# A change to a kernel

A Trainium2 kernel in raw Bass. Each change is traced through the code before it is run; then its result is given, and at the end why.

## The inputs

From the reference program:

~~~python
kernel_name = 'mk_gps_d2_gnn_r16_cf0e25'
~~~

The reference program's inputs, by name, type and shape:

~~~text
x: float32 [3125, 256]
src: int32 [100000]
dst: int32 [100000]
edge_weight: float32 [100000]
L0_gnn_eps: float32 [1]
L0_gnn_W1: float32 [256, 512]
L0_gnn_b1: float32 [512]
L0_gnn_W2: float32 [512, 256]
L0_gnn_b2: float32 [256]
L0_gnn_gamma: float32 [256]
L0_gnn_beta: float32 [256]
L0_mix_t: float32 [4]
L0_mix_w_qkv: float32 [256, 384]
L0_mix_mem_kv: float32 [2, 4, 32, 4]
L0_mix_w_out: float32 [128, 256]
L0_mix_b_out: float32 [256]
L0_mix_g_out: float32 [256]
L0_mix_g_pre: float32 [256]
L0_ffn_Wg: float32 [8, 256]
L0_ffn_bg: float32 [8]
L0_ffn_W1: float32 [8, 1024, 256]
L0_ffn_b1: float32 [8, 1024]
L0_ffn_W2: float32 [8, 256, 1024]
L0_ffn_b2: float32 [8, 256]
L1_gnn_W1: float32 [256, 256]
L1_gnn_b1: float32 [256]
L1_gnn_W2: float32 [256, 256]
L1_gnn_b2: float32 [256]
L1_mix_w_qkv: float32 [1536, 256]
L1_mix_w_out: float32 [256, 512]
L1_mix_b_out: float32 [256]
L1_ffn_Wr: float32 [256, 8]
L1_ffn_W1s: float32 [256, 1024]
L1_ffn_b1s: float32 [1024]
L1_ffn_W2s: float32 [1024, 256]
L1_ffn_b2s: float32 [256]
L1_ffn_W1p: float32 [8, 256, 1024]
L1_ffn_b1p: float32 [8, 1024]
L1_ffn_W2p: float32 [8, 1024, 256]
L1_ffn_b2p: float32 [8, 256]
~~~

## The kernel

This version passes the check below. Parts that the changes do not touch are left out, as marked.

~~~python
from contextlib import ExitStack
import concourse.bass as bass
from concourse import mybir
F32 = mybir.dt.float32
I32 = mybir.dt.int32
BF16 = mybir.dt.bfloat16
F32R = mybir.dt.float32r
ALU = mybir.AluOpType
ACT = mybir.ActivationFunctionType
AX = mybir.AxisListType.X
AXY = mybir.AxisListType.XY
N = 3125
D = 256
T = 25
G = 7
NP = T * 128
# ... lines 17 to 28 left out
NSLOT = 32
# ... lines 30 to 57 left out
def program(nc, ctx, a, out):
    at, sems = {}, {}
    def S(name):
        if name not in sems:
            sems[name] = ctx.enter_context(nc.semaphore(name))
        return sems[name]
# ... lines 64 to 78 left out
    XT = sb("XT", [128, 2, NP])
# ... lines 80 to 126 left out
    B = [b[:, :] for b in bankt]
# ... lines 128 to 150 left out
    def keys(t, o):
        return t[:, o:o + WINDOWS].bitcast(BF16).rearrange("p (w two) -> p w two", two=2)
    lo2, key2 = keys(DR, 1600), keys(DR, 0)
# ... lines 154 to 318 left out
    def keys_act(e):
        for f in range(FILLS):
            e.wait_ge(S("keyT"), f + 1)
            e.copy(lo2[:, windows_of(f), :], twice(fill_of(f))).then_inc(S("lo16"), 1)
# ... lines 323 to 335 left out
    def highs_act(e, f):
        e.wait_ge(S("keyT"), 2 * FILLS + f + 1)
        e.copy(parts2[f][:, :, 0, :], twice(part_of(f))).then_inc(S("lo16"), 1)
    def dve_step(f, k):
        return FILLS + 4 * (f // 2) + 2 * k + f % 2 + 1
    def act_step(f, k):
        return FILLS + 6 * (f // 2) + 2 * k + f % 2 + 1
    def rest_of(f):
        o = windows_of(f)
        return left[f][:, 0:o.stop - o.start]
    def first_rest_dve(e, f):
        e.wait_ge(S("lo16"), act_step(f, 0))
        e.tensor_tensor(rest_of(f), part_of(f), parts2[f][:, :, 0, 0], ALU.subtract).then_inc(S("key16"), 1)
    def mids_act(e, f):
        e.wait_ge(S("key16"), dve_step(f, 0))
        e.copy(parts2[f][:, :, 1, :], twice(rest_of(f))).then_inc(S("lo16"), 1)
    def second_rest_dve(e, f):
        e.wait_ge(S("lo16"), act_step(f, 1))
        e.tensor_tensor(rest_of(f), rest_of(f), parts2[f][:, :, 1, 0], ALU.subtract).then_inc(S("key16"), 1)
    def lows_act(e, f):
        e.wait_ge(S("key16"), dve_step(f, 1))
        e.copy(parts2[f][:, :, 2, :], twice(rest_of(f))).then_inc(S("lo16"), 1)
    st6 = small[:, 100:250].rearrange("p (t k) -> p t k", k=6)
    mv = small[:, 250:300].rearrange("p (t k) -> p t k", k=2)
    rstd = small[:, 300:325]
    nbias = small[:, 350:375]
    PAIRS = (T + 1) // 2
    def pair(p):
        return 2 * p, min(2, T - 2 * p)
    def add_pe(e, k, p, ready):
        t0, n = pair(p)
        ready(t0, n)
        if p >= 2:
            e.wait_ge(S("xadd"), PAIRS * (k // 2) + p - 1)
        for j in range(n):
            for c in range(2):
                t = e.transpose(B[4 + p % 2][:, j * D + c * 128:j * D + (c + 1) * 128],
                                (XT, H)[k // 2][:, c, (t0 + j) * 128:(t0 + j + 1) * 128], ident)
        t.then_inc(S("addT"), 1)
    def add_dve(e, k, p):
        t0, n = pair(p)
        e.wait_ge(S("addT"), PAIRS * (k // 2) + p + 1)
        e.tensor_tensor(X[:, t0:t0 + n, :], X[:, t0:t0 + n, :],
                        B[4 + p % 2][:, 0:n * D].rearrange("p (t d) -> p t d", d=D), ALU.add).then_inc(S("xadd"), 1)
        e.wait_ge(S("xadd"), PAIRS * (k // 2) + p + 1)
    def normed(k, g):
        return (2 * T + G) * k + 2 * (normed_tiles(k, g)[-1] + 1) + g + 1
    def statistics_dve(e, k, g, ready):
        ts = normed_tiles(k, g)
        n = normed(k, g) - 1 - 2 * len(ts)
        for t in ts:
            ready(t)
            e.bn_stats(st6[:, t, :], X[:, t, :]).then_inc(S("norm"), 1)
        for j, t in enumerate(ts):
            e.wait_ge(S("norm"), n + j + 1)
            e.bn_aggr(mv[:, t, :], st6[:, t, :]).then_inc(S("norm"), 1)
        e.wait_ge(S("norm"), n + 2 * len(ts))
    def norm_dve(e, k, ready, spare=None):
        for g in range(G):
            ts, i = normed_tiles(k, g), G * k + g + 1
            o = slice(ts[0], ts[-1] + 1)
            statistics_dve(e, k, g, ready)
            e.tensor_scalar(rstd[:, o], mv[:, o, 1], 1.0, 1e-5, ALU.mult, ALU.add).then_inc(S("var"), 1)
            e.wait_ge(S("std"), i)
            e.reciprocal(rstd[:, o], rstd[:, o]).then_inc(S("norm"), 1)
            e.wait_ge(S("norm"), normed(k, g))
            e.scalar_tensor_tensor(nbias[:, o], mv[:, o, 0], -1.0, rstd[:, o], ALU.mult, ALU.mult).then_inc(S("nb"), 1)
            if g:
                turn_dve(e, k, g - 1)
            if spare is not None:
                spare(g)
        turn_dve(e, k, G - 1)
    def norm_act(e, k, spare=None):
        for g in range(G):
            ts, i = normed_tiles(k, g), G * k + g + 1
            o = slice(ts[0], ts[-1] + 1)
            e.wait_ge(S("var"), i)
            e.sqrt(rstd[:, o], rstd[:, o]).then_inc(S("std"), 1)
            e.wait_ge(S("nb"), i)
            for t in ts:
                e.activation(XN[:, t, :], X[:, t, :], ACT.Identity, scale=rstd[:, t:t + 1],
                             bias=nbias[:, t:t + 1]).then_inc(S("xn"), 1)
            if g:
                turn_act(e, k, g - 1)
# ... lines 420 to 429 stand in the diff
                if c == 0:
                    e.wait_ge(S("xn"), T * k + t + 1)
                m = e.transpose(bk[:, j * 128:(j + 1) * 128], XN[:, t, c * 128:(c + 1) * 128], ident)
            m.then_inc(S("xT"), 1)
    BOTH = {1: (3, 4, 5, 6)}
# ... lines 435 to 450 stand in the diff
        for t in normed_tiles(k, g):
            for c in range(2):
                m = e.matmul(B[7][:, t * 8:t * 8 + 128].rearrange("p (r k) -> p r k", k=8), XT[:, c, t * 128:(t + 1) * 128],
                             wg[k // 2][:, c, :].unsqueeze(1).to_broadcast([128, 16, 8]),
                             start=(c == 0), stop=(c == 1), skip_group_check=True)
        if g == G - 1:
            m.then_inc(S("score"), 1)
    def warm_pe(e, bank, n):
        for _ in range(n):
            e.matmul(B[bank][:, 0:128], ident, tri, start=True, stop=True)
    def norm_pe(e, k, ready=None):
        for g in range(G):
            if ready is not None:
                for p in range(2 * g, min(2 * g + 2, PAIRS)):
                    add_pe(e, k, p, ready)
# ... lines 466 to 472 stand in the diff
        if ready is not None:
            scores_pe(e, k, G - 2)
            scores_pe(e, k, G - 1)
    def x_added(e, k):
        def ready(t):
            if t == 0 and k == 1:
                e.wait_ge(S("x_re"), 80)
            if t % 2 == 0:
                add_dve(e, k, t // 2)
        return ready
    def x_back(e):
        def ready(t):
            if t in BACK:
                e.wait_ge(S(f"sp{BACK.index(t)}"), 16)
        return ready
    class Group:
        def __init__(self, wide, base, space, n):
            self.wide, self.base, self.space, self.n = wide, base, space, n
        def rows_of_blocks(self, k):
            o = self.base + k * self.space
            return self.wide[:, o:o + (128 + k) * self.n].rearrange("p (t c) -> p t c", c=128 + k)
        def q(self):
            return self.rows_of_blocks(0)
        def k(self, n):
            return self.rows_of_blocks(1)[:, 0:n, 0:128]
        def one(self):
            return self.rows_of_blocks(2)[:, :, 128:129]
        def tile(self, i, k):
            o = self.base + k * self.space + (128 + k) * i
            return self.wide[:, o:o + 128 + (k == 2)]
        def qkv(self, i):
            o, s = self.base + 128 * i, self.space + i
            return self.wide[:, o:o + 3 * s].rearrange("p (k c) -> p k c", c=s)[:, :, 0:128]
    wide_r1 = nc.alloc_sbuf_tensor_at("wide_r1", [128, 4096], F32, offset=at["R1"])
    sections = [Group(wide_wb, 0, 2838, 22), Group(wide_r1, 2048, 388, 3)]
    QT = [sections[t // 22].tile(t % 22, 0) for t in range(T)]
    KT = [sections[t // 22].tile(t % 22, 1) for t in range(T)]
    VT = [sections[t // 22].tile(t % 22, 2) for t in range(T)]
    groups = [(sections[0].q()[:, 0:11, :], sections[0].k(22)[:, 0:11, :], 0, 11),
              (sections[0].q()[:, 11:22, :], sections[0].k(22)[:, 11:22, :], 11, 11),
              (sections[1].q(), sections[1].k(3), 22, 3)]
    sd = small[:, 300:350].rearrange("p (k t) -> p k t", k=2)
    rs = small[:, 832:857]
    grow = small[:, 325:350]
    qm, qd = small[:, 375:475], small[:, 475:575]
    km, kb, kmore = small[:, 575:703], small[:, 704:832], small[:, 100:228]
    k2 = small[:, 904:906]
    s2, r2 = small[:, 906:931], small[:, 931:956]
    cwo = yob[1][:, 0, :]
    qt = [SC[:, i, :] for i in range(2)]
    junk = [yob[0][:, 0, :], yob[0][:, 1, :], yob[1][:, 1, :], SC[:, 2, 0:D]]
    LENGTHS = {2: slice(0, 12), 4: slice(12, 20), 6: slice(20, T)}
    M0P_KMAX, M0P_KALL, M0P_CTX, M0P_MASKED, M0P_CWO = range(5)
    M0A_PLACES, M0A_KEXP, M0A_MEM = WG - COUNTED, WG - COUNTED + 1, WG - COUNTED + 5
    M0V_W, M0V_RS, M0V_GROW, M0V_REL, M0V_KMAX, M0V_DIAG, M0V_KSUB, M0V_MEM, M0V_MASKED, M0V_CTX, M0V_CWO = (
        0, 2, 5, 6, 7, 8, 9, 13, 14, 15, 16)
    HEAD_SCALE = 32 ** -0.5
    def rows_of(t):
        return 128 if t < T - 1 else LAST
    def full_of(t0, n):
        return n if t0 + n < T else n - 1
    def qk_bank(t):
        return B[4 + t % 4]
    def out_bank(t):
        return B[2 + 2 * (t // 4 % 2) + t % 4 // 2]
    def out_of(t):
        return out_bank(t)[:, t % 2 * D:(t % 2 + 1) * D]
    def tiles_evacuated(g):
        return range(4 * (g - 2), T if g == G - 1 else 4 * (g - 1)) if g >= 2 else range(0)
    def first_norm_dve(e, c):
        for g in range(G):
            ts, i = tiles_of(g), g + 1
            o = slice(ts[0], ts[-1] + 1)
            if g == 0:
                e.wait_ge(S("x_in0"), 16)
                e.wait_ge(S("set"), 4)
            if g == 3:
                e.wait_ge(S("x_in1"), 32)
            statistics_dve(e, 0, g, lambda t: None)
            c.add(e.tensor_scalar(sd[:, 1, o], mv[:, o, 1], 1.0, None, ALU.mult))
# ... lines 553 to 615 left out
    def first_products_pe(e, g):
        if g == 0:
            e.wait_ge(S("mix0_dve"), M0V_W + 2)
        e.wait_ge(S("xt0"), g + 1)
        e.wait_ge(S("xt1"), g + 1)
        for t in tiles_of(g):
            if t >= 4:
                e.wait_ge(S("qkv"), t - 3)
            e.matmul(qk_bank(t)[:, 0:384], XT[:, 0, t * 128:(t + 1) * 128], gw[:, 0, :], start=True, stop=False)
            e.matmul(qk_bank(t)[:, 0:384], XT[:, 1, t * 128:(t + 1) * 128], gw[:, 1, :], start=False, stop=True).then_inc(S("qk"), 1)
    def mix0_pe(e):
# ... lines 627 to 630 left out
        warm_pe(e, 2, 24)
# ... lines 632 to 644 left out
        for j in range(G + 1):
            if j < G:
# ... lines 647 to 651 left out
                for k, t in enumerate(tiles_of(j)):
# ... lines 653 to 661 left out
    def outs_pe(e, j):
# ... lines 663 to 665 left out
        for k, t in enumerate(tiles_of(j)):
# ... lines 667 to 677 left out
    def mix0_act(e):
# ... lines 679 to 684 left out
        for i, (_, k, t0, n) in enumerate(groups):
# ... lines 686 to 694 left out
        for j in range(G + 1):
            if j < G:
# ... lines 697 to 700 left out
                e.copy(qt[j % 2][:, 0:n], B[j % 2][:, 0:n]).then_inc(S("qt"), 1)
# ... lines 702 to 852 left out
    def hots_pe(e, n):
# ... lines 854 to 856 left out
        for w in octets(n):
            bk = B[w % 4]
# ... lines 859 to 864 left out
            for q in range(4):
# ... lines 866 to 868 left out
                e.matmul(bk[:, o:o + 2 * KEYS], lo, key[:, 0:2 * KEYS], start=(q == 0), stop=False, skip_group_check=True)
                for p in (2, 3):
                    m = e.matmul(bk[:, o + KEYS:o + 2 * KEYS], lo, key[:, p * KEYS:(p + 1) * KEYS],
                                 start=False, stop=(q == 3 and p == 3), skip_group_check=True)
            m.then_inc(S("win"), 1)
    def hots_act(e, n):
        for w in octets(n):
# ... lines 876 to 885 left out
            for i, (to, name) in enumerate(((CNT, "cev"), (AWB, "wev"))):
                e.copy(to[b % 2][:, :, 8 * j:8 * j + 8].rearrange("p h (q r) -> p q h r", r=2), bank[:, :, i]).then_inc(S(name), 1)
# ... lines 888 to 906 left out
    def sums_pe(e, b, i):
        bk = B[4 + b % 2]
# ... lines 909 to 915 left out
        for h in range(T * i // 8, T * (i + 1) // 8):
            for x in (xnh, xnl):
                m = e.matmul(bk[:, 0:D], CNT[b % 2][:, h, :], x[:, h * D:(h + 1) * D],
# ... lines 919 to 921 left out
    def sums_act(e, b):
# ... lines 923 to 925 left out
        e.copy(sums[b % 2], B[4 + b % 2][:, 0:D]).then_inc(S("sev"), 1)
# ... lines 927 to 931 left out
    def sums_dve(e, b):
        n = columns_of(b)
        to = XT[:, :, 128 * b:128 * b + n]
# ... lines 935 to 943 left out
    def layer1_pe(e, q, hc):
# ... lines 945 to 953 left out
        for c in range(2):
            m = e.matmul(B[6 + hc // 2][:, hc % 2 * 256:hc % 2 * 256 + w], w1[:, c, hc * 128:(hc + 1) * 128], XT[:, c, o],
# ... lines 956 to 973 left out
    def layer2_act(e, q):
# ... lines 975 to 977 left out
        for c in range(2):
            e.activation(XT[:, c, o], B[6][:, c * 256:c * 256 + w], ACT.Identity, bias=b2c[:, c:c + 1]).then_inc(S("lay"), 1)
    def stats_dve(e, q):
        o = pair_cols(q)
        e.wait_ge(S("lay"), 6 * q + 6)
        for c in range(2):
            e.bn_stats(bst[:, c, q, :], XT[:, c, o.start:min(N, o.stop)]).then_inc(S("bst"), 1)
# ... lines 985 to 989 left out
    def layers_pe(e, b, i):
        for part, (later, at) in enumerate(PARTS_AT):
# ... lines 992 to 1004 left out
    def count_act(e):
        highs_act(e, 2)
        for b in range(T + 6):
            for i in range(8):
                if has_batch(b, i):
                    hots_act(e, 8 * b + i)
                if b == 0 and 1 <= i < 6:
                    if i == 1:
                        e.wait_ge(S("fold"), 2 * WG)
                    e.copy(xnh[:, fifth(i - 1)], xn_all[:, fifth(i - 1)]).then_inc(S("xnh"), 1)
# ... lines 1015 to 1028 left out
    def count_dve(e, d):
# ... lines 1030 to 1061 left out
        for j in range(SHARED_BANDS):
            h = XT[:, 1, fives(j)]
# ... lines 1064 to 1067 left out
    def count_pool(e):
# ... lines 1069 to 1073 left out
        with e.Else():
# ... lines 1075 to 1079 left out
            e.tensor_scalar(XT[:, :, :], XT[:, :, :], epsc, None, ALU.mult).then_inc(S("xts"), 1)
            e.wait_ge(S("xts"), 3)
            with e.Fori(0, EDGES) as i:
                s, d = ends(e, i)
                for c in range(2):
                    e.dma_start(XT[:, c, bass.ds(d, 1)], XD[bass.ds(s, 1), c * 128:(c + 1) * 128].rearrange("o p -> p o"),
# ... lines 1086 to 1128 left out
    def band_act(e, j):
        for c in range(1 if j < SHARED_BANDS else 2):
            h = XT[:, c, fives(j)]
# ... lines 1132 to 1197 left out
    def route_act(e, L):
# ... lines 1199 to 1216 left out
        e.copy(r.probT, B[7][0:2 * T + 1, 384:512]).then_inc(S("probs"), 1)
# ... lines 1218 to 1425 left out
    wbr2, xtr, drr = rounded("WB", 2 * PC, P1 + P2), rounded("XT", 2 * PC), rounded("DR", PC)
    r1r, war, scr = rounded("R1", 2 * PC), rounded("wa", PC), rounded("SC", 4 * TS)
    xt_all = XT[:, :, :].rearrange("p c n -> p (c n)")
# ... lines 1429 to 1469 left out
    def load_sp(e, L, half, u, i):
# ... lines 1471 to 1474 left out
        for k, (f, t) in enumerate(span[half]):
# ... lines 1476 to 1511 left out
    def parts_act(e, L, half, u, pieces=(0, 1)):
# ... lines 1513 to 1515 left out
        for k in pieces:
            e.wait_ge(S(f"raw{half}{k}"), 16 * (u + 1))
            if k == 0 and last is not None:
# ... lines 1519 to 1521 left out
                else:
                    e.wait_ge(S("yd"), last + 1)
            e.copy(h[:, k * HID:(k + 1) * HID], wraw[half][k][:, 0:HID]).then_inc(name, 1)
        if 1 not in pieces:
            return
        e.copy(b, wraw[half][1][:, HID:]).then_inc(name, 1)
# ... lines 1528 to 1539 left out
    def scale_act(e, L, i):
# ... lines 1541 to 1543 left out
        e.wait_ge(S("yd"), f + 1)
# ... lines 1545 to 1583 left out
    def turned_act(e, L, i):
# ... lines 1585 to 1588 left out
        e.copy(xh_, B[4]).then_inc(S("xs"), 1)
# ... lines 1590 to 1603 left out
    def second_dve(e, L, i):
# ... lines 1605 to 1610 left out
        e.tensor_tensor(yob[s % 2][:, :, :], B[5 + f % 2].rearrange("p (s d) -> p s d", s=2),
                        b2.unsqueeze(1).to_broadcast([128, 2, D]), ALU.add).then_inc(S("yd"), 1)
# ... lines 1613 to 1639 left out
    def out_dve(e, L, i):
        if_used(e, L, i, lambda: second_dve(e, L, i), lambda: owed(e, "yd", tile_of(L, i), 1))
    def first_pe(e, L, f, u, w):
# ... lines 1643 to 1645 left out
        for hp in range(4):
            if f:
                e.wait_ge(S("act1"), 4 * (f - 1) + hp + 1)
            for q in range(2):
                hc = 2 * hp + q
                for c in range(2):
                    for n, (p, x) in enumerate(((wh, xh_), (wh, xl_), (wl, xh_))):
# ... lines 1653 to 1655 left out
    def second_pe(e, L, f, u, w):
# ... lines 1657 to 1660 left out
        if f >= 2:
            e.wait_ge(S("yd"), f - 1)
        bk = B[5 + f % 2]
        for s in range(w // 128):
            for hc in range(8):
                for n, (x, p) in enumerate(((hh, wh), (hh, wl), (hl, wh))):
                    m = e.matmul(bk[:, s * D:(s + 1) * D], x[:, hc * w + s * 128:hc * w + (s + 1) * 128],
# ... lines 1668 to 1680 left out
    def slots_pe(e, L):
        turned_pe(e, L, 0)
        for i in range(NSLOT):
# ... lines 1684 to 1695 left out
            if i == 0 and L == 0:
                warm_pe(e, 5, 10)
# ... lines 1698 to 1766 left out
    def shared_x(i):
        return XT[:, :, i * TS:i * TS + shared_w(i)]
    def shared_dve(e, i):
# ... lines 1770 to 1778 left out
        e.tensor_tensor(xv, xv, b2.unsqueeze(1).to_broadcast([128, n, D]), ALU.add).then_inc(S("yd"), 1)
    def shared_sp(e, i):
        n = shared_w(i) // 128
        e.wait_ge(S("yd"), NSLOT + i + 1)
# ... lines 1783 to 1813 left out
    xth, xtl = (v.rearrange("p (c n) -> p c n", c=2) for v in (hr_[:, :], XNr[:, :]))
    kvh, kvl = (piece(wbr2, i).rearrange("p (c n) -> p c n", c=2) for i in range(2))
# ... lines 1816 to 1828 left out
    def key_bank(t):
        return B[t % 4]
    def value_bank(t):
        return B[4 + t % 3]
    def cols_of(g):
        return slice(g * 512, min((g + 1) * 512, NP))
    def key_weights_act(e):
        e.wait_ge(S("centred"), 2)
        for c in range(2):
            e.copy(kvh[:, c], wkv[:, c]).then_inc(S("high1"), 1)
    def key_weights_dve(e):
        for i in range(2):
            e.wait_ge(S("high1"), 0 + i + 1)
            e.tensor_tensor(kvl[:, i], wkv[:, i], kvh[:, i].bitcast(F32), ALU.subtract).then_inc(S("low1"), 1)
    def split_act(e, g):
        e.wait_ge(S("xt0"), 2 * G + g + 1)
        e.wait_ge(S("xt1"), 2 * G + g + 1)
        for c in range(2):
            e.copy(xth[:, c, cols_of(g)], XT[:, c, cols_of(g)]).then_inc(S("high1"), 1)
    def split_dve(e, g):
        for k in range(2):
            e.wait_ge(S("high1"), 2 + 2 * g + k + 1)
            e.tensor_tensor(xtl[:, k, cols_of(g)], XT[:, k, cols_of(g)], xth[:, k, cols_of(g)].bitcast(F32),
                            ALU.subtract).then_inc(S("low1"), 1)
    def mix1_act(e):
        for t in range(T + 2):
            if t >= 2:
                _, g8 = norms_of(t - 2)
                e.wait_ge(S("kvnorm"), t - 1)
                e.sqrt(g8, g8).then_inc(S("kvroot"), 1)
            if t >= T:
                continue
            sq = sqbuf[t % 2]
            if t >= 2:
                e.wait_ge(S("kvsum"), t - 1)
            for c2, bk in enumerate((key_bank(t), value_bank(t))):
                e.wait_ge(S("kvm"), 2 * t + c2 + 1)
                e.activation(sq[:, c2 * 512:(c2 + 1) * 512], bk, ACT.Square).then_inc(S("kvsq"), 1)
            if t >= 4:
                e.wait_ge(S("dots"), t - 3)
            e.copy(kvbuf[t % 4][:, 512:1024], value_bank(t)).then_inc(S("vals"), 1)
            if t % 4 == 0 and t + 4 < T:
                split_act(e, t // 4 + 1)
    def mix1_dve(e, c):
        for t in range(T + 2):
            if t >= 2:
                _, g8 = norms_of(t - 2)
                e.wait_ge(S("kvroot"), t - 1)
                c.add(e.reciprocal(g8, g8))
                if t >= 6:
                    e.wait_ge(S("dots"), t - 5)
                c.wait()
                e.tensor_tensor(kvbuf[(t - 2) % 4][:, 0:512].rearrange("p (g d) -> p g d", d=64),
                                key_bank(t - 2).rearrange("p (g d) -> p g d", d=64),
                                g8.unsqueeze(2).to_broadcast([128, 8, 64]), ALU.mult).then_inc(S("keys"), 1)
            if t >= T:
                continue
            v16, g8 = norms_of(t)
            if t >= 4:
                e.wait_ge(S("keys"), t - 3)
            e.wait_ge(S("kvsq"), 2 * t + 2)
            e.tensor_reduce(v16, sqbuf[t % 2].rearrange("p (g d) -> p g d", d=64), AX, ALU.add).then_inc(S("kvsum"), 1)
            e.wait_ge(S("kvsum"), t + 1)
            c.add(e.tensor_scalar(v16, v16, 1.0 / 64, 1e-5, ALU.mult, ALU.add))
            c.wait()
            e.tensor_tensor(g8, v16[:, 0:8], v16[:, 8:16], ALU.mult).then_inc(S("kvnorm"), 1)
            if t % 4 == 0 and t + 4 < T:
                split_dve(e, t // 4 + 1)
        for t in range(3):
            project_low(e, 0, t)
        e.wait_ge(S("dots"), T)
        e.scalar_tensor_tensor(bd, dt4, 1.0 / N, mask64.unsqueeze(1).to_broadcast([128, 4, 128]),
                               ALU.mult, ALU.mult).then_inc(S("mixed_dve"), 1)
        for t in range(3, 5):
            project_low(e, 0, t)
        for i in range(2):
            e.wait_ge(S("mixed_pe"), MIXP_RJ + i + 1)
            e.tensor_copy(rj[:, 2 * i:2 * i + 2, :], B[RJ_BANKS[i]].rearrange("p (j n) -> p j n", j=2)).then_inc(S("mixed_dve"), 1)
        for t in range(5, 8):
            project_low(e, 0, t)
        e.wait_ge(S("mixed_pe"), MIXP_MW + 1)
        e.tensor_copy(mw, B[MW_BANK].rearrange("p (c n) -> p c n", c=2)).then_inc(S("mixed_dve"), 1)
        biases_dve(e, c)
        for t in range(8, T):
            project_low(e, 0, t)
        for t in range(T):
            e.wait_ge(S("mixed_pe"), MIXP_OUT + t + 1)
            e.tensor_tensor(X[:, t, :], X[:, t, :], out_bank1(t)[:, 0:D], ALU.add).then_inc(S("mixed_dve"), 1)
            e.wait_ge(S("mixed_dve"), MIXV_OUT + 2 * (t + 1) - 1)
# ... lines 1918 to 1928 stand in the diff
                for j in range(4):
                    m = e.matmul(dt4[:, j, :], kb_[0:r, 512 + j * 128:512 + (j + 1) * 128], kb_[0:r, j * 128:(j + 1) * 128],
                                 start=(t == 3 and j == 0), stop=(t == T + 2), skip_group_check=True)
                m.then_inc(S("dots"), 1)
# ... lines 1933 to 1950 stand in the diff
        e.wait_ge(S("w_o"), 32)
        for j in range(4):
            m = e.matmul(B[RJ_BANKS[j // 2]][:, j % 2 * D:(j % 2 + 1) * D], bd[:, j, :], wo1[:, j, :],
                         start=(j % 2 == 0), stop=(j % 2 == 1), skip_group_check=True)
            if j % 2:
                m.then_inc(S("mixed_pe"), 1)
        for t in range(5, 8):
            project_tile_pe(e, 0, t)
        e.wait_ge(S("mixed_dve"), MIXV_RJ + 2)
        for c in range(2):
            for j in range(4):
                m = e.matmul(B[MW_BANK][:, c * D:(c + 1) * D], wq[:, j, c * 128:(c + 1) * 128], rj[:, j, :],
                             start=(c == 0 and j == 0), stop=(j == 3), skip_group_check=True)
        m.then_inc(S("mixed_pe"), 1)
        for t in range(8, T):
            project_tile_pe(e, 0, t)
        e.wait_ge(S("mixed_dve"), MIXV_MW + 1)
        for t in range(T):
            if t >= 3:
                e.wait_ge(S("mixed_dve"), MIXV_OUT + 2 * (t - 2) - 1)
            bk = out_bank1(t)
            e.matmul(bk[:, 0:D], XT[:, 0, t * 128:(t + 1) * 128], mw[:, 0, :], start=True, stop=False)
            e.matmul(bk[:, 0:D], XT[:, 1, t * 128:(t + 1) * 128], mw[:, 1, :], start=False, stop=True).then_inc(S("mixed_pe"), 1)
    b9 = small[:, 964:968].rearrange("p (k c) -> p k c", k=2)
    wbr = rounded("wb_", D)
    lows = ([war[:, i * D:(i + 1) * D] for i in range(4)] + [r1r[:, i * D:(i + 1) * D] for i in range(16)]
            + [war[:, i * D:(i + 1) * D] for i in range(4, 8)] + [wbr[:, :]])
    highs = [XNr[:, t * D:(t + 1) * D] for t in range(T)]
    cs = [SC[:, i, 0:PW] for i in range(2)]
    NW = PB * T
    def conv_source(k):
        return (XT, H)[k]
    def convolved_to(n):
        return 2 * min((n + PW - 1) // PW, PB)
    def last_in(p):
        return max(g for g in range(PB) if g % 4 == p)
    def project_tile_pe(e, k, t):
        src, bk = conv_source(k), project_bank(k, t)
        if k:
            if t >= 6:
                e.wait_ge(S("lows"), T * k + t - 5)
            else:
                e.wait_ge(S("cfree"), 2 * last_in(t // 2) + 2)
            e.wait_ge(S("conv"), convolved_to((t + 1) * 128))
        elif t >= 5:
            e.wait_ge(S("lows"), t - 4)
        elif t < 3:
            e.wait_ge(S("vals"), T - 2 + t)
        for c in range(2):
            m = e.matmul(bk[:, 0:D], src[:, c, t * 128:(t + 1) * 128], gc[k][:, c, :], start=(c == 0), stop=(c == 1))
        m.then_inc(S("proj"), 1)
    def project_act(e, k):
        e.wait_ge(S("dinv"), 1)
        for t in range(T):
            e.wait_ge(S("proj"), T * k + t + 1)
            e.activation(highs[t], project_bank(k, t)[:, 0:D], ACT.Copy, scale=dcol[:, t:t + 1]).then_inc(S("highs"), 1)
    def project_low(e, k, t):
        if t == 0:
            e.wait_ge(S("dinv"), 1)
        e.wait_ge(S("highs"), T * k + t + 1)
        e.scalar_tensor_tensor(lows[t], project_bank(k, t)[:, 0:D], dcol[:, t:t + 1], highs[t].bitcast(F32),
                               ALU.mult, ALU.subtract).then_inc(S("lows"), 1)
    def split_w(m):
        return SPLIT[m % PR][:, 0:PW], SPLIT[m % PR][:, PW:2 * PW]
    def weights_landed(m):
        return 16 * (m // PR + 1)
    def conv_sp(e, k):
        if k == 0:
            wait_aw(e)
            e.wait_ge(S("fill"), 16 * NF)
            e.wait_ge(S("settled"), 1)
        for n in range(NW):
            m = NW * k + n
            band, st = divmod(n, T)
            if m >= PR:
                e.wait_ge(S("wlow"), m - PR + 1)
            e.dma_start(RAW[m % PR], AW[st * 128:(st + 1) * 128, band * PW:(band + 1) * PW]).then_inc(S(f"ab{m % PR}"), 16)
            if k and band and st == T - 1:
                last_rows_sp(e, band - 1)
    def own_columns(n):
# ... lines 2031 to 2047 left out
    def weight_high(e, m):
# ... lines 2049 to 2053 left out
        e.copy(split_w(m)[0], RAW[m % PR]).then_inc(S("whigh"), 1)
# ... lines 2055 to 2096 left out
    def conv_pe(e, k):
        for band in range(PB):
# ... lines 2099 to 2104 left out
            for st in range(T):
# ... lines 2106 to 2110 left out
                for c in range(2):
                    o = slice(c * 128, (c + 1) * 128)
                    for i, (x, y) in enumerate(((highs, ah), (highs, al), (lows, ah))):
# ... lines 2114 to 2139 left out
    def last_add_pe(e, g):
        ts = normed_tiles(3, g)
        e.wait_ge(S("conv"), 2 * PB + 2 * (g + 1))
        if g:
            e.wait_ge(S("xadd"), PAIRS + g)
            e.wait_ge(S("xt1"), G * 3 + g)
        for j, t in enumerate(ts):
# ... lines 2147 to 2150 left out
    def last_turn_pe(e, g):
        ts = normed_tiles(3, g)
        e.wait_ge(S("xn"), T * 3 + ts[-1] + 1)
        e.wait_ge(S("xadd"), PAIRS + g + 1)
        if g:
            e.wait_ge(S("xt0"), G * 3 + g)
        for c in range(2):
            for j, t in enumerate(ts):
                m = e.transpose(B[turn_banks(g)[c]][:, j * 128:(j + 1) * 128], staged(t)[:, c * 128:(c + 1) * 128], ident)
            m.then_inc(S("xT"), 1)
    def last_scores_pe(e, g):
        e.wait_ge(S("xt0"), G * 3 + g + 1)
        e.wait_ge(S("xt1"), G * 3 + g + 1)
        for t in normed_tiles(3, g):
            for c in range(2):
                m = e.matmul(B[7][:, t * 8:t * 8 + 8], XT[:, c, t * 128:(t + 1) * 128], wg[1][:, c, :],
# ... lines 2167 to 2192 left out
    def last_moments_dve(e, g):
        ts = normed_tiles(3, g)
        n = last_done(g) + 1
        o = slice(ts[0], ts[-1] + 1)
        for j, t in enumerate(ts):
# ... lines 2198 to 2202 left out
        ts = normed_tiles(3, g)
# ... lines 2204 to 2208 left out
    def last_turn_dve(e, g):
        ts = normed_tiles(3, g)
        e.wait_ge(S("xT"), 2 * (G * 3 + g) + 2)
        e.tensor_copy(XT[:, 1, ts[0] * 128:(ts[-1] + 1) * 128], B[turn_banks(g)[1]][:, 0:len(ts) * 128]).then_inc(S("xt1"), 1)
# ... lines 2213 to 2222 left out
            last_turn_dve(e, g)
    def last_root_act(e, g):
        ts = normed_tiles(3, g)
        o = slice(ts[0], ts[-1] + 1)
        e.wait_ge(S("var"), G * 3 + g + 1)
        e.sqrt(rstd[:, o], rstd[:, o]).then_inc(S("std"), 1)
    def last_rows_act(e, g, j):
        t = BANDS[g] + j
        if j == 0:
            e.wait_ge(S("nb"), G * 3 + g + 1)
            if g >= 2:
                e.wait_ge(S("xT"), 2 * (G * 3 + g - 1))
                e.wait_ge(S("xd_out"), 160 + 16 * (g - 1))
        e.activation(staged(t), X[:, t, :], ACT.Identity, scale=rstd[:, t:t + 1],
                     bias=nbias[:, t:t + 1]).then_inc(S("xn"), 1)
    def last_turn_act(e, g):
        ts = normed_tiles(3, g)
        e.wait_ge(S("xT"), 2 * (G * 3 + g) + 1)
        e.copy(XT[:, 0, ts[0] * 128:(ts[-1] + 1) * 128], B[turn_banks(g)[0]][:, 0:len(ts) * 128]).then_inc(S("xt0"), 1)
    def last_norm_act(e, g, st):
        if st == 13:
            last_root_act(e, g)
        if 15 <= st < 15 + len(normed_tiles(3, g)):
            last_rows_act(e, g, st - 15)
        if st == 20:
            last_turn_act(e, g)
    def last_rows_sp(e, g):
        ts = normed_tiles(3, g)
        e.wait_ge(S("xn"), T * 3 + ts[-1] + 1)
        e.dma_start(XD[ts[0] * 128:(ts[-1] + 1) * 128, :].rearrange("(t p) d -> p t d", p=128),
                    staged_group(g)).then_inc(S("xd_out"), 16)
    def x_ready(e, k):
        def ready(t):
            e.wait_ge(S("xadd"), PAIRS * (k // 2) + t // 2 + 1)
        return ready
    def xn_ready(e, k):
        def ready(t):
            e.wait_ge(S("xn"), T * k + t + 1)
        return ready
    def sp_program(e):
        early_sp(e)
        e.wait_ge(S("qk"), T)
        store_sp(e, XD, XN, "xd_out", xn_ready(e, 0))
        zero_sp(e)
        late_sp(e)
        for g in range(5):
            e.wait_ge(S("xmix"), (5 * g + 4) // 2 + 1)
            e.dma_start(Y[g * 640:(g + 1) * 640, :].rearrange("(t p) d -> p t d", p=128),
                        X[:, 5 * g:5 * g + 5, :]).then_inc(S(f"x_out{g // 3}"), 16)
        weights_out_sp(e)
        reload_sp(e)
        weights_sp(e)
        store_sp(e, Y, X, "y_out", x_ready(e, 1))
        store_sp(e, XD, XN, "xd_out", xn_ready(e, 1))
        begin_sp(e, 0)
        slots_sp(e, 0)
        fetch_sp(e)
        roots_sp(e)
        e.wait_ge(S("dots"), T)
        conv_sp(e, 0)
        conv_sp(e, 1)
        e.wait_ge(S("wmm"), 2 * NW)
        load_sp(e, 1, 0, SHARED, None)
        load_sp(e, 1, 1, SHARED, None)
        last_rows_sp(e, G - 1)
        between(e, iter(()), lambda i: None, lambda: begin_sp(e, 1), lambda i: shared_sp(e, i))
        slots_sp(e, 1)
        wait_out(e)
        wait_all_added(e, 1)
    def act_program(e):
        loads_act(e)
        windows_act(e)
        first_norm_act(e)
        mix0_act(e)
        count_act(e)
        bn_act(e)
        norm_act(e, 1, lambda g: later_bands_act(e, g))
        finish(route_act(e, 0))
        parts_act(e, 0, 0, 0)
        e.wait_ge(S("slots"), 1)
# ... lines 2303 to 2309 stand in the diff
        project_act(e, 1)
        conv_act(e, 1)
        parts_act(e, 1, 0, SHARED)
        def begin():
            e.wait_ge(S("slots"), 3)
            parts_act(e, 1, 0, use_of(1, 0))
        def tile(i):
            first_act(e, 1, NSLOT + i, SHARED, shared_w(i))
            if i == 0:
                last_root_act(e, G - 1)
                parts_act(e, 1, 1, SHARED)
                for j in range(4):
                    last_rows_act(e, G - 1, j)
            if i == 1:
                last_turn_act(e, G - 1)
        between(e, route_act(e, 1), tile, begin, lambda i: None)
        slots_act(e, 1)
    def pool_program(e):
        windows_pool(e)
        degrees_pool(e)
        count_pool(e)
        e.wait_ge(S("xd_out"), 160)
        e.wait_ge(S("fill"), 16 * NF)
        gather_pool(e, 0, 0)
        slots_pool(e, 0, lambda: e.wait_ge(S("y_out"), 80))
        own_edges_pool(e, 0)
        own_edges_pool(e, 1)
        between(e, iter(()), lambda i: None, lambda: gather_pool(e, 1, 0), lambda i: None)
        slots_pool(e, 1, lambda: wait_out(e))
    def dve_program(e):
        c = Chain(e, S("chain"))
        sets_dve(e, c)
        windows_dve(e, c)
        first_norm_dve(e, c)
        mix0_dve(e, c)
        count_dve(e, c)
        norm_dve(e, 1, x_added(e, 1))
        finish(route_dve(e, 0, c))
        parts_dve(e, 0, 0, 0)
# ... lines 2349 to 2355 stand in the diff
            project_low(e, 1, t)
        conv_dve(e, 1, c)
        parts_dve(e, 1, 0, SHARED)
        halves_dve(e, shared_x(0), NSLOT, TS)
        last_add_dve(e, G - 1)
        for j in range(4):
            last_statistics_dve(e, G - 1, j)
        last_moments_dve(e, G - 1)
        steps = route_dve(e, 1, c)
        def tile(i):
            first_dve(e, 1, NSLOT + i, shared_w(i))
            if i == 0:
                last_scales_dve(e, G - 1)
                parts_dve(e, 1, 1, SHARED)
            if i == 1:
                last_turn_dve(e, G - 1)
            if i + 1 < SHT:
                halves_dve(e, shared_x(i + 1), NSLOT + i + 1, shared_w(i + 1))
        between(e, steps, tile, lambda: parts_dve(e, 1, 0, use_of(1, 0)), lambda i: shared_dve(e, i))
        slots_dve(e, 1, c)
    def pe_program(e):
        first_norm_pe(e)
        mix0_pe(e)
        count_pe(e)
        e.wait_ge(S("wev"), OCTETS)
        warm_pe(e, 0, 18)
        norm_pe(e, 1, h_scaled(e))
        warm_pe(e, 6, 26)
        finish(route_pe(e, 0))
# ... lines 2385 to 2390 stand in the diff
        for t in range(T):
            project_tile_pe(e, 1, t)
        conv_pe(e, 1)
        warm_pe(e, 4, 14)
        last_add_pe(e, G - 1)
        warm_pe(e, 6, 14)
        def tile(i):
            first_pe(e, 1, NSLOT + i, SHARED, shared_w(i))
            if i == 0:
                warm_pe(e, 6, 8)
            if i == 1:
                last_turn_pe(e, G - 1)
        def second(i):
            second_pe(e, 1, NSLOT + i, SHARED, shared_w(i))
            if i == 0:
                last_scores_pe(e, G - 1)
        between(e, route_pe(e, 1), tile, lambda: None, second)
        slots_pe(e, 1)
    block = ctx.enter_context(nc.Block())
    @block.sync
    def _(e):
        sp_program(e)
    @block.scalar
    def _(e):
        act_program(e)
    @block.gpsimd
    def _(e):
        pool_program(e)
    @block.vector
    def _(e):
        dve_program(e)
    @block.tensor
    def _(e):
        pe_program(e)
def _layout(i):
    import numpy as np
    f = {k: np.asarray(v) for k, v in i.items()}
    def flat(v, pad):
        return np.concatenate([v, np.asarray(pad, v.dtype)])
    def pcol(v):
        return v.reshape(-1, 128).T
    def pack(w1, b1, w2, b2):
        n = w1.shape[0]
        return np.concatenate([
            w1.reshape(n, 2, 128, HID).transpose(0, 2, 1, 3).reshape(n, 128, 2 * HID),
            b1.reshape(n, 8, 128).transpose(0, 2, 1),
            w2.reshape(n, 8, 128, D).transpose(0, 2, 1, 3).reshape(n, 128, 8 * D),
            np.broadcast_to(b2[:, None, :], (n, 128, D))], axis=2)
    k = np.arange(128)
    window = np.arange(WG)[None, :] * 128 + k[:, None]
    dst = flat(f["dst"], NP + np.arange(EP - EDGES))
    src = flat(f["src"], np.full(EP - EDGES, NP - 1))
    ew = flat(f["edge_weight"], np.zeros(EP - EDGES))
    consts = np.concatenate([
        np.eye(128), k[:, None] < k[None, :], k[:, None] // 32 == k[None, :] // 32, k[:, None] // 64 == k[None, :] // 64,
        np.broadcast_to(np.arange(8), (128, 8)), (k < LAST)[:, None],
        np.broadcast_to(np.arange(NSLOT) * TS, (128, NSLOT)), np.where(window < WINDOWS, 2 * window, -10000) - 0.5,
        np.broadcast_to(k, (128, 128)),
        np.where(np.arange(T) * 128 + k[:, None] < N, np.arange(T) * 128 + k[:, None] + 1, 0), NP + 128 + k[:, None], NP + 256 + k[:, None]], axis=1).astype(np.float32)
    mem = f["L0_mix_mem_kv"].reshape(2, 128, 4)
    return {
        "x": f["x"], "src": src, "dst": dst, "ew": ew, "edges": np.stack([dst, src, ew.view(np.int32)], axis=1).reshape(-1),
        "first": dst[0:784 * 128:128],
        "consts": consts,
        "g_w1": f["L0_gnn_W1"], "g_w2": f["L0_gnn_W2"], "eps": f["L0_gnn_eps"],
        "m_wqkv": f["L0_mix_w_qkv"], "m_wout": f["L0_mix_w_out"], "m_bout": f["L0_mix_b_out"], "m_gout": f["L0_mix_g_out"],
        "m_mk": mem[0], "m_mkT": mem[0].T, "m_mvT": mem[1].T,
        "f0_wg": f["L0_ffn_Wg"].reshape(8, 2, 128).transpose(2, 1, 0).reshape(128, 16), "f0_bg": f["L0_ffn_bg"],
        "f1_wg": f["L1_ffn_Wr"].reshape(2, 128, 8).transpose(1, 0, 2).reshape(128, 16),
        "c_w1": f["L1_gnn_W1"], "c_w2": f["L1_gnn_W2"],
        "l_wq": f["L1_mix_w_qkv"][0:512], "l_wkv": f["L1_mix_w_qkv"][512:].T, "l_wout": f["L1_mix_w_out"].T,
        "l_bout": f["L1_mix_b_out"],
        "cols": np.concatenate([pcol(f["L0_gnn_b1"]), pcol(f["L0_gnn_b2"]), pcol(f["L0_gnn_gamma"]), pcol(f["L0_gnn_beta"]),
                                pcol(f["L0_mix_g_pre"]), pcol(f["L1_gnn_b1"]), pcol(f["L1_gnn_b2"])], axis=1),
        "f0_pack": pack(f["L0_ffn_W1"].transpose(0, 2, 1), f["L0_ffn_b1"], f["L0_ffn_W2"].transpose(0, 2, 1), f["L0_ffn_b2"]),
        "f1_pack": pack(np.concatenate([f["L1_ffn_W1p"], f["L1_ffn_W1s"][None]]),
                        np.concatenate([f["L1_ffn_b1p"], f["L1_ffn_b1s"][None]]),
                        np.concatenate([f["L1_ffn_W2p"], f["L1_ffn_W2s"][None]]),
                        np.concatenate([f["L1_ffn_b2p"], f["L1_ffn_b2s"][None]])),
    }
# ... lines 2471 to 2485 left out
~~~

## The check

Each version is built for the chip and then run in the instruction-level simulator with its race detector on. The run must end, and the outputs must be finite and agree with the reference within bounds. A version can fail by a data race, a semaphore race, a deadlock, NaN or inf, wrong values, a read of memory that it has not written, or a refusal by the build. The simulator fills memory that was never written with NaN and refuses most reads of bytes that still belong to an earlier tile.

## Change 1, to the kernel above

~~~diff
--- before.py
+++ after.py
@@ -420,10 +420,12 @@
             if spare is not None:
                 spare(g)
         turn_act(e, k, G - 1)
+    def turn_bank(k, g, c):
+        return B[(2, 3, 6, 7)[2 * (g % 2) + c]] if k == 2 else B[(2 * g + c) % 4]
     def turn_pe(e, k, g):
         ts = normed_tiles(k, g)
         for c in range(2):
-            bk = B[(2 * g + c) % 4]
+            bk = turn_bank(k, g, c)
             if g >= 2:
                 e.wait_ge(S(f"xt{c}"), G * k + g - 1)
             for j, t in enumerate(ts):
@@ -435,16 +437,16 @@
     def turn_act(e, k, g):
         ts = normed_tiles(k, g)
         e.wait_ge(S("xT"), 2 * (G * k + g) + 1)
-        e.copy(XT[:, 0, ts[0] * 128:(ts[-1] + 1) * 128], B[2 * g % 4][:, 0:len(ts) * 128]).then_inc(S("xt0"), 1)
+        e.copy(XT[:, 0, ts[0] * 128:(ts[-1] + 1) * 128], turn_bank(k, g, 0)[:, 0:len(ts) * 128]).then_inc(S("xt0"), 1)
         if g in BOTH.get(k, ()):
             e.wait_ge(S("xT"), 2 * (G * k + g) + 2)
-            e.copy(XT[:, 1, ts[0] * 128:(ts[-1] + 1) * 128], B[(2 * g + 1) % 4][:, 0:len(ts) * 128]).then_inc(S("xt1"), 1)
+            e.copy(XT[:, 1, ts[0] * 128:(ts[-1] + 1) * 128], turn_bank(k, g, 1)[:, 0:len(ts) * 128]).then_inc(S("xt1"), 1)
     def turn_dve(e, k, g):
         if g in BOTH.get(k, ()):
             return
         ts = normed_tiles(k, g)
         e.wait_ge(S("xT"), 2 * (G * k + g) + 2)
-        e.tensor_copy(XT[:, 1, ts[0] * 128:(ts[-1] + 1) * 128], B[(2 * g + 1) % 4][:, 0:len(ts) * 128]).then_inc(S("xt1"), 1)
+        e.tensor_copy(XT[:, 1, ts[0] * 128:(ts[-1] + 1) * 128], turn_bank(k, g, 1)[:, 0:len(ts) * 128]).then_inc(S("xt1"), 1)
     def scores_pe(e, k, g):
         e.wait_ge(S("xt0"), G * k + g + 1)
         e.wait_ge(S("xt1"), G * k + g + 1)
@@ -466,7 +468,10 @@
             if g:
                 turn_pe(e, k, g - 1)
             if ready is None:
-                warm_pe(e, 7, 6)
+                if g < 5:
+                    warm_pe(e, 5, 6)
+                else:
+                    keys_values_pe(e, g - 5)
             if ready is not None and g >= 2:
                 scores_pe(e, k, g - 2)
         turn_pe(e, k, G - 1)
@@ -1918,11 +1923,26 @@
             e.tensor_tensor(X[:, t, :], X[:, t, :], bout1, ALU.add).then_inc(S("mixed_dve"), 1)
             if t % 4 == 3 and t // 4 < PR - 1:
                 weight_low(e, t // 4)
+    EARLY = 2
+    def keys_values_pe(e, t):
+        if t == 0:
+            e.wait_ge(S("low1"), 2)
+        if t % 4 == 0:
+            e.wait_ge(S("low1"), 2 + 2 * (t // 4) + 2)
+        for c2, bk in enumerate((key_bank(t), value_bank(t))):
+            if c2 == 0 and t >= 4:
+                e.wait_ge(S("keys"), t - 3)
+            if c2 == 1 and t >= 3:
+                e.wait_ge(S("vals"), t - 2)
+            for c in range(2):
+                for n, (x, w) in enumerate(((xth, kvh), (xth, kvl), (xtl, kvh))):
+                    m = e.matmul(bk, x[:, c, t * 128:(t + 1) * 128], w[:, c, c2 * 512:(c2 + 1) * 512],
+                                 start=(c == 0 and n == 0), stop=(c == 1 and n == 2))
+            m.then_inc(S("kvm"), 1)
     def mix1_pe(e):
         e.wait_ge(S("xt0"), 3 * G)
         e.wait_ge(S("xt1"), 3 * G)
-        e.wait_ge(S("low1"), 0 + 2)
-        for t in range(T + 3):
+        for t in range(EARLY, T + 3):
             if t >= 3:
                 r, kb_ = rows_of(t - 3), kvbuf[(t - 3) % 4]
                 e.wait_ge(S("keys"), t - 2)
@@ -1933,18 +1953,7 @@
             if t >= T:
                 project_tile_pe(e, 0, t - T)
                 continue
-            if t % 4 == 0:
-                e.wait_ge(S("low1"), 2 + 2 * (t // 4) + 2)
-            for c2, bk in enumerate((key_bank(t), value_bank(t))):
-                if c2 == 0 and t >= 4:
-                    e.wait_ge(S("keys"), t - 3)
-                if c2 == 1 and t >= 3:
-                    e.wait_ge(S("vals"), t - 2)
-                for c in range(2):
-                    for n, (x, w) in enumerate(((xth, kvh), (xth, kvl), (xtl, kvh))):
-                        m = e.matmul(bk, x[:, c, t * 128:(t + 1) * 128], w[:, c, c2 * 512:(c2 + 1) * 512],
-                                     start=(c == 0 and n == 0), stop=(c == 1 and n == 2))
-                m.then_inc(S("kvm"), 1)
+            keys_values_pe(e, t)
         for t in range(3, 5):
             project_tile_pe(e, 0, t)
         e.wait_ge(S("mixed_dve"), MIXV_BD + 1)
@@ -2303,7 +2312,7 @@
         e.wait_ge(S("xd_out"), 160)
         slots_act(e, 0)
         key_weights_act(e)
-        norm_act(e, 2, lambda g: split_act(e, 0) if g == G - 1 else None)
+        norm_act(e, 2, lambda g: split_act(e, 0) if g == 4 else None)
         mix1_act(e)
         project_act(e, 0)
         conv_act(e, 0)
@@ -2349,7 +2358,7 @@
         centre_dve(e, c)
         slots_dve(e, 0, c)
         key_weights_dve(e)
-        norm_dve(e, 2, x_back(e), lambda g: split_dve(e, 0) if g == G - 1 else None)
+        norm_dve(e, 2, x_back(e), lambda g: split_dve(e, 0) if g == 4 else None)
         mix1_dve(e, c)
         conv_dve(e, 0, c)
         for t in range(T):
@@ -2385,6 +2394,7 @@
         warm_pe(e, 6, 50)
         slots_pe(e, 0)
         warm_pe(e, 7, 50)
+        e.wait_ge(S("yd"), NSLOT)
         norm_pe(e, 2)
         mix1_pe(e)
         conv_pe(e, 0)
~~~

### Trace

1. The hunks in order.
- `turn_bank(k, g, c)` is new: banks 2,3 (even g) and 6,7 (odd g) when k == 2, otherwise the old `(2 * g + c) % 4`. `turn_pe`, `turn_act` and `turn_dve` use it.
- `norm_pe` without `ready`: filler moves from bank 7 to bank 5 for g < 5; g = 5, 6 run `keys_values_pe(0)` and `(1)`, touching banks 0,4 and 1,5, `low1` and `kvm`.
- `mix1_pe` starts at `EARLY` = 2. Its block of matmuls and waits moves into `keys_values_pe`.
- `split_act(e, 0)` and `split_dve(e, 0)` move from g == 6 to g == 4, touching `xth`, `xtl`, `high1`, `low1`.
- `pe_program` adds `wait_ge(S("yd"), NSLOT)` before `norm_pe(e, 2)`.

2. Do producer and readers of a turn still name one bank? For k = 1, `turn_act` had `B[2 * g % 4]`, which equals `(2g+0)%4`; channel 1 is textually equal. For k = 2: g=0 gives 2,3; g=1 gives 6,7; g=3 gives 6,7; g=6 gives 2,3. At g >= 2 the PE waits `xt{c} >= 14 + g - 1`. For g=2 that is 15, the evacuation of group 0 from the same bank; for g=6 it is 19, group 4. Each reuse is two groups apart and waits for exactly that group.

3. Who read banks 2,3,5,6,7 before? `second_pe` writes `B[5 + f % 2]`: f=30 in bank 5, f=31 in bank 6. Both are read by `second_dve`, which increments `yd`. The filler writes bank 5 as soon as `norm_pe` begins, and its matmuls have no wait of their own. The new wait for 32 covers f=31, hence f=30 too. `shared_sp` waits `NSLOT + i + 1` on the same semaphore for the next tiles, so layer 0 contributes exactly 32, and `owed(e, "yd", ...)` pays for skipped slots. The wait needs DVE work, and the ACT and Pool work that this waits for, behind matmuls that the PE has already issued, so it closes no cycle. Turn 0 into banks 2,3 also waits for `xn` of tiles 0 to 3, which ACT issues after `slots_act`; DVE has passed `slots_dve` for it to get `nb`. Bank 7 keeps the old `warm_pe(e, 7, 50)` in front, and turn 1 follows on the same engine.

4. Does the early split overwrite live XN? `xtl` is a view of `XNr` as `p (c n)` with n = NP = 3200. `cols_of(0)` is 0:512. Channel 0 covers elements 0..511, XN tiles 0 and 1. Channel 1 covers 3200..3711, which lies in tiles 12 (3072..3327), 13 and 14 (3584..3839). Those tiles belong to group 3 of four tiles; the body of `normed_tiles` is left out, but `split_act` pairs group g with 512 columns and 25 tiles make seven such groups. At g=4 `norm_dve` runs `turn_dve(e, k, 3)` before `spare(4)`. It waits `xT >= 2*17+2 = 36`, the last transpose of group 3. So the PE has finished reading tiles 12 to 15 before `xtl` is written. ACT's writes to those tiles precede the transposes. Later ACT writes go to tiles 16 to 24, elements 4096 upward, clear of both ranges. The choice of 4 is the first g for which this holds.

5. Are `xth` inputs ready? `split_act(0)` waits `xt0 >= 15` and `xt1 >= 15`, group 0 of k=2. `xth` lives in `hr_`, whose allocation is left out; printed norm k=2 code does not touch H, because `ready` is None and `add_pe` is not called.

6. Can the new order deadlock? PE at g=4 issues turn 3, needing `xn` of group 3 and `xt` 17 and 18 at most. ACT at g=4 finishes its rows, runs `turn_act(3)`, then `split_act(0)`, giving `high1` 3 and 4 after the two of `key_weights_act`. DVE at g=4 finishes `nb`, runs `turn_dve(3)`, then `split_dve(0)`, waiting 3 and 4, giving `low1` 3 and 4. PE at g=5 issues turn 4, which needs group 4's `xn` (already before ACT's split), then waits `low1 >= 2` and `>= 4`. Nothing that raises `low1` to 4 needs turn 4. At g=6, turn 5 needs group 5 rows; these need no PE work beyond turn 4. No cycle forms.

7. Banks of the early products. t=0: key B[0], value B[4]; t=1: B[1], B[5]. No k=2 turn uses 0, 1, 4 or 5. Slot readers of them on ACT and DVE precede `high1` 4 and `low1` 4 on in-order queues (the Trainium skill's PSUM page calls those queues strict FIFO), and PE waits for 4. B[5] was filled by PE's own filler, whose result nobody reads, and the matmul with `start=True` overwrites it. Operands `kvh`, `kvl` are covered by `low1 >= 2`.

8. Can early `kvm` release consumers too soon? Values 1 to 4 arrive before PE's own `xt0/xt1 >= 21` wait. `mix1_act` still sits behind `turn_act(6)`, which waits only for channel 0 of turn 6. Channel 1 may still read XN tile 24 while ACT squares B[0] into `sqbuf[0]`. Would that be XN? `xtl` fills all of XN in this phase, so `sqbuf` and `kvbuf` must lie elsewhere. Their lines are left out. PE is writing bank 3 while ACT reads bank 0 or 4, so no bank conflict of the PSUM page arises. `split_act(1)` writes only `xth`. `split_dve(1)` writes XN tiles 2,3 and 14 to 16, after `turn_dve(6)` has waited for every transpose.

9. The remainder of `mix1_pe`. t=2 uses B[2] and B[6]: B[2] was turn 6, B[6] turn 5, both evacuated by `xt0 >= 21`. t=3 uses B[3] and B[4], after `xt1 >= 21` and `vals >= 1`; the dot products begin at t=3 as `start=(t == 3 ...)` expects, so starting at 2 skips none. t=4 waits `low1 >= 6` and `keys >= 1`. `kvm` rises two per tile, 50 in all, without a duplicate or gap. The former `low1 >= 2` wait survives inside `keys_values_pe(0)`.

10. Weighing: nothing found fails. The riskiest new access is the early `xtl` write over XN tiles 12 to 14, ordered by `turn_dve(3)`'s wait on `xT` at 36. Second is the bank 5 filler, ordered by the `yd` wait. Residual doubt lies in unprinted aliases of `hr_` and `sqbuf`. The forecast is a pass.

Verdict before the run: it passes the check (chance of passing: 88 in 100).

### Result

The version passed the check. It also gave the right result on a Trainium2 chip.

## Why change 1 passed

A near version failed with a data race:

~~~text
PsumBankConflict: PSUM bank conflict (core 0): PE WRITE(bank5) and the earlier DVE READ(bank5) both use PSUM bank 5, partitions 0-31, and nothing orders them: the earlier instruction is DVE instruction #1531 and engine PE is only synchronized with DVE instructions through #1527.
Prior Instruction I-15941 : DVE TensorTensor wait:S[late0]>=64 out=[dt.float32@yo0_set:[[512, 128], [1, 512]]] in=[dt.float32@bank5_set:[[512, 128], [1, 512]], dt.float32@rows_set:[[776, 128], [0, 2], [1, 256]]] op=AluOpType.add  update:S[yd]++1
[cut]
~~~

From that version to this one:

~~~diff
--- before.py
+++ after.py
@@ -2395,4 +2395,5 @@
         slots_pe(e, 0)
         warm_pe(e, 7, 50)
+        e.wait_ge(S("yd"), NSLOT)
         norm_pe(e, 2)
         mix1_pe(e)
~~~

The place most easily broken is bank 5 at the start of `norm_pe(e, 2)`. `second_pe` writes `bk = B[5 + f % 2]`, and `second_dve` reads that bank in `e.tensor_tensor(yob[s % 2][:, :, :], B[5 + f % 2]...)`, then increments `yd`. For layer 0 the last odd and even slots are f=31 in bank 6 and f=30 in bank 5. The changed filler, `warm_pe(e, 5, 6)`, writes bank 5 with no wait of its own; the old filler used bank 7, which no slot result uses.

The added `e.wait_ge(S("yd"), NSLOT)` holds the PE until the results of all 32 slots, skipped slots apart, have been read.

The near version differs only by that line. Its message names PE WRITE(bank5) against a DVE TensorTensor that reads `bank5_set`, adds a second operand and performs `S[yd]++1`, with PE synchronised only through DVE #1527 and the read at #1531. That is the `second_dve` read; that the PE write is the filler is likely, since the message does not print that instruction.

The deciding rule, that two engines must be ordered on one PSUM bank, comes from the message and agrees with the Trainium skill's page on PSUM, which asks for a guard by bank × quadrant.

The trace in hindsight. The forecast was right. Step 3 decided it: it found the bank 5 filler without a wait and closed it with `yd` at 32, the line the near version lacks. Recounting confirms `xt` 15 and 19, `xT` 36, `low1` 4 and 50 `kvm` increments.

One number is off. Step 6 says that turn 3 needs "`xt` 17 and 18 at most", but `turn_pe` waits for `G * k + g - 1`, which is 14 + 3 - 1 = 16 on both channels; 18 would be group 3's own evacuation. The slip does not change the conclusion that no cycle forms. Step 8's tile ranges hold: columns 512:1024 of channel 0 are elements 512 to 1023, tiles 2 and 3; channel 1 is 3712 to 4223, elements in tiles 14, 15 and 16. Its "`xtl` fills all of XN" holds too: 2 × 3200 = 6400 elements is all of XN's 25 × 256.

Steps 4, 5 and 8 rested on left-out lines for `normed_tiles`, `hr_`, `sqbuf` and `kvbuf`; the pass settles those doubts for the simulator.

To carry over. When filler matmuls move to another PSUM bank, find the last reader or writer of that bank on every other engine and the wait that puts the first filler after it, because a result nobody reads is still a write.
